# A change to a kernel

A Trainium2 kernel in raw Bass. Each change is traced through the code before it is run; then its result is given, and at the end why.

## The inputs

From the reference program:

~~~python
kernel_name = 'mk_gps_d1_gnn_r16_367c94'
~~~

The reference program's inputs, by name, type and shape:

~~~text
x: float32 [6250, 256]
src: int32 [100000]
dst: int32 [100000]
edge_weight: float32 [100000]
L0_gnn_W: float32 [256, 256]
L0_gnn_b: float32 [256]
L0_gnn_gamma: float32 [256]
L0_gnn_beta: float32 [256]
L0_mix_Wq: float32 [256, 256]
L0_mix_Wkv: float32 [512, 256]
L0_mix_Wproj: float32 [256, 256]
L0_mix_bproj: float32 [256]
L0_ffn_gate_w: float32 [256, 16]
L0_ffn_gate_b: float32 [16]
L0_ffn_w1: float32 [16, 256, 512]
L0_ffn_b1: float32 [16, 512]
L0_ffn_w2: float32 [16, 512, 256]
L0_ffn_b2: float32 [16, 256]
L0_ffn_gamma: float32 [256]
L0_ffn_beta: float32 [256]
~~~

## The kernel

This version passes the check below. Parts that the changes do not touch are left out, as marked.

~~~python
import math
from contextlib import ExitStack
import numpy as np
import concourse.bass as bass
from concourse import mybir
N = 6250
E = 100000
D = 256
P = 128
NT = 49
NP = NT * P
LASTN = N - 48 * P
G = 98
GE = 1024
PAD = G * GE - E
M = 80
RT = 8
RC = RT * P
EXP = 16
CAP = 6528
DROWS = EXP * CAP + P
AROWS = NP + P
ROW = 258
NI = 113
RS = 5
def spread(edges):
    p = min(max(edges / E, 0.0), 1.0)
    return 7.0 * math.sqrt(E * p * (1 - p)) / (E / N)
def plan():
    last = []
    for t in range(NT):
        hi = min(P * (t + 1), N)
        g = 0
        while g < G - 1:
# ... lines 35 to 37 left out
            g += 1
        last.append(g)
    lo, hi, need = [], [], []
    for g in range(G):
        lo.append(P * sum(1 for t in range(NT) if last[t] < g))
        start = GE * g - PAD
        top = start / E * N + spread(start) + M + 8
        tl = min(NT - 1, max(int(math.ceil(top / P)) - 1, 0))
        need.append(tl)
        hi.append(min(P * (tl + 1), NP) - M)
    for g in range(G):
        hi[g] = max(hi[g], lo[g])
    return last, lo, hi, need
LAST, LO, HI, NEED = plan()
class Sem:
    def __init__(self, handle):
        self.handle = handle
        self.count = 0
def build(nc, A, out):
    f32 = mybir.dt.float32
    f16 = mybir.dt.float16
    bf16 = mybir.dt.bfloat16
    i32 = mybir.dt.int32
    u32 = mybir.dt.uint32
    ALU = mybir.AluOpType
    ACT = mybir.ActivationFunctionType
    AX = mybir.AxisListType
    SP, POOL, SC, V, PE = nc.sync, nc.gpsimd, nc.scalar, nc.vector, nc.tensor
    ctx = ExitStack()
    def sb(name, shape, dt):
        return ctx.enter_context(nc.sbuf_tensor(name, shape, dt))
    def dram(name, shape, dt):
        return nc.dram_tensor(name, shape, dt, kind="Internal").ap()
    queue = {"sp": [], "pool": [], "act": [], "dve": [], "pe": []}
    sems = {}
    def sem(name):
        if name not in sems:
            sems[name] = Sem(ctx.enter_context(nc.semaphore("k_" + name)))
        return sems[name]
    def emit(eng, method, args, kw, w, s, by):
        tok = None
        if s is not None:
            q = sem(s)
            q.count += by
            tok = (q, q.count)
            s = q
        queue[eng].append((method, args, kw, [x for x in w if x is not None], s, by))
        return tok
    def dve(method, *args, w=(), s=None, **kw):
        return emit("dve", method, args, kw, w, s, 1)
    def act(method, *args, w=(), s=None, **kw):
        return emit("act", method, args, kw, w, s, 1)
    def pe(method, *args, w=(), s=None, **kw):
        return emit("pe", method, args, kw, w, s, 1)
    def pool(method, *args, w=(), s=None, **kw):
        return emit("pool", method, args, kw, w, s, 1)
    def dma(eng, o, i, w=(), s=None):
        m = {"sp": SP, "act": SC, "pool": POOL}[eng].dma_start
        return emit(eng, m, (o, i), {}, w, s, 16)
    def call(eng, fn, w=(), s=None, by=1):
        return emit(eng, fn, (), {}, w, s, by)
    big = sb("big", [P, 32768], f32)
    big16 = big[:, :].bitcast(f16)
    RA, RB, RCC = 0, NT * 256, 2 * NT * 256
    xa = big[:, RA:RA + NT * 256].rearrange("p (t c) -> p t c", c=256)
    xb = big[:, RB:RB + NT * 256].rearrange("p (t c) -> p t c", c=256)
    yhl = big16[:, 2 * RB:2 * RB + NT * 512].rearrange("p (t c) -> p t c", c=512)
    degrow = big[0:2, RCC:RCC + NP + M]
    wslot = big16.rearrange("p (e c) -> p e c", c=4096)
    rawslot = big[:, :].rearrange("p (e c) -> p e c", c=2048)
    acc = sb("acc", [P, 2, RC + M], f32)
    src = sb("src", [P, G * 8], i32)
    loc = sb("loc", [P, G * 8], f16)
    w12 = sb("w12", [P, 2, G * 8], f16)
    ring = sb("ring", [P, RS, 4, 512], f16)
    oh = sb("oh", [P, 2, 3, 2, M, 4], f16)
    offs = sb("offs", [1, 2, 100], i32)
    flag = sb("flag", [1, 4], i32)
    ident = sb("ident", [P, P], f32)
    ident16 = sb("ident16", [P, P], f16)
    halfi = sb("halfi", [P, P], f32)
    tri = sb("tri", [P, P], f16)
    ones16 = sb("ones16", [P, P], f16)
    iota = sb("iota", [P, M, 4], f16)
    wq = sb("wq", [P, 2, 256], f32)
    wg = sb("wg", [P, 2, 256], f32)
    gw = sb("gw", [P, 2, EXP], f32)
    mm_ = sb("mm", [P, 2, 256], f32)
    ks = sb("ks", [P, 2, P], f32)
    rows3 = sb("rows3", [P, 2, 256], f32)
    bank = sb("bank", [48, 1296], bf16)
    sel = sb("sel", [48, EXP], bf16)
    sel32 = sb("sel32", [48, EXP + 3], f32)
    iota16 = sb("iota16", [P, EXP], u32)
    tokid = sb("tokid", [P, NT], i32)
    tailt = sb("tailt", [P, EXP], f32)
    head = sb("head", [1, EXP], f32)
    stat = sb("stat", [P, 6, NT], f32)
    tinyv = sb("tinyv", [P, 2], f32)
    join = sb("join", [1, 4], f32)
    pscr = sb("pscr", [1, 1], f32)
    seen_tail = sb("seen_tail", [1, EXP], f32)
    misc = sb("misc", [P, 5504], f32)
    misc16 = misc[:, :].bitcast(f16)
    miscf = [0]
    def cut(n):
        a = miscf[0]
        miscf[0] += n
        return misc[:, a:a + n]
    xbuf = [cut(256) for _ in range(2)]
    xtb = [cut(256) for _ in range(2)]
    eb, rb, qb = cut(256), cut(256), cut(256)
    hb, ub, zb = cut(256), cut(256), cut(256)
    t1b, ztb = eb, ub
    rowb = [cut(260) for _ in range(2)]
    small = [cut(96) for _ in range(1)][0]
    itemb = miscf[0]
    itrow = [cut(260) for _ in range(3)]
    izt = [cut(256).bitcast(f16) for _ in range(1)]
    ih = [cut(512).bitcast(f16) for _ in range(1)]
    iy = [cut(256) for _ in range(2)]
    assert miscf[0] - itemb >= 2048 and miscf[0] <= 5504, (miscf[0], itemb)
    isml = sb("isml", [1, 4, 64], f32)
    imax = sb("imax", [1, 4, 8], u32)
    ioff = sb("ioff", [1, 4, 4], i32)
    gmax = sb("gmax", [P, 8], f32)
    gidx = sb("gidx", [P, 8], u32)
    gm = sb("gm", [P, 2, EXP], f16)
    slot = sb("slot", [P, 2], i32)
    pb = [ctx.enter_context(nc.psum_tensor(f"pb{i}", [P, 512], f32)) for i in range(8)]
    ytab = dram("ytab", [NP, 512], f16)
    xtd = dram("xtd", [P, NT * 256], f32)
    accd0 = dram("accd0", [P, NT * 256], f32)
    disp = dram("disp", [DROWS, ROW], f32)
    accd = dram("accd", [AROWS, 256], f32)
    zd = dram("zd", [NP, 256], f32)
    x3 = A["x_pt"].rearrange("p (t c) -> p t c", c=256)
    ringf = ring[:, :, :, :].rearrange("p a b c -> p (a b c)").bitcast(f32)
    dsti = ringf[:, 0:784].bitcast(i32)
    wf = ringf[:, 784:1568]
    tmp = ringf[:, 1568:2352]
    tmp2 = ringf[:, 2352:3136]
    basei = ringf[:, 3136:3234].bitcast(i32)
    lohi = ringf[:, 3234:3430]
    good = ringf[:, 3430:3528]
    cnts = ringf[:, 3528:3626]
    basef = ringf[:, 3626:3724]
    dstf = misc[:, 0:784]
    sw16 = misc16[:, 2 * 784:4 * 784].rearrange("p (a c) -> p a c", a=2)
    t_dst = dma("sp", dsti, A["dstT"], s="ld_dst")
    t_w = dma("act", wf, A["wT"], s="ld_w")
    dma("sp", basei, A["gbase"], s="ld_base")
    t_base = dma("sp", lohi, A["lohi"], s="ld_base")
    t_iota = dma("act", iota[:, :, :], A["iota"], s="ld_iota")
    dma("act", ones16[:, :], A["ones16"], s="ld_iota")
    t_iota = dma("act", ident[:, :], A["ident"], s="ld_iota")
    xtok = []
    for i in range(7):
        xtok.append(dma("sp", xa[:, 7 * i:7 * i + 7, :], x3[:, 7 * i:7 * i + 7, :], s=f"ld_x{i}"))
    t_src = dma("act", src[:, :], A["srcT"], s="ld_src")
    wkv = misc[:, 1568:2592].rearrange("p (h c) -> p h c", h=2)
    wpj = misc[:, 2592:3104].rearrange("p (h c) -> p h c", h=2)
    vb = [misc[:, 3104 + 264 * i:3104 + 264 * i + 264].rearrange("p (h c) -> p h c", h=2) for i in range(2)]
    kb = [misc[:, 3632 + 256 * i:3632 + 256 * i + 256] for i in range(2)]
    ke = [misc[:, 4144 + 256 * i:4144 + 256 * i + 256] for i in range(2)]
    kr = [misc[:, 4656 + 256 * i:4656 + 256 * i + 256] for i in range(2)]
    bmask = misc[:, 5168:5296]
    ctm = misc[:, 5296:5424]
    t_wkv = dma("act", wkv, A["WkvT"], s="ld_wkv")
    for o, n in ((wpj, "WprojT"), (bmask, "bmask"), (wq[:, :, :], "WqT"), (wg[:, :, :], "Wg"),
                 (gw[:, :, :], "gw"), (ident16[:, :], "ident16"), (halfi[:, :], "halfi"), (tri[:, :], "tri"),
                 (rows3[:, :, :], "rows3"), (sel32[:, :], "sel"), (iota16[:, :], "iota16"), (tokid[:, :], "tokid"),
                 (tailt[:, :], "tail0"), (head[:, :], "tail0r"), (tinyv[:, :], "lastv")):
        t_cst = dma("act", o, A[n], s="ld_cst")
    braw = acc[0:48, :, :].rearrange("p a b -> p (a b)")[:, 0:1296]
    bmk = isml[:, :, :]
    t_bank = dma("act", braw, A["biasraw"], s="ld_bank")
    i_ps = pool(POOL.memset, pscr[:, :], 0.0, s="pscr")
    call("act", lambda e: e.preload_act_table_set("natural_log_exp_and_others"))
    i_v = dve(V.memset, vb[0][:, :, 128:130], 1.0, s="vone")
    i_v = dve(V.memset, vb[1][:, :, 128:130], 1.0, s="vone")
    i_deg = dve(V.memset, degrow, 0.0, s="deg0")
    g8 = lambda a: a.rearrange("p (g k) -> p g k", k=8)
    bc8 = lambda a: a.unsqueeze(2).to_broadcast([P, G, 8])
    a0 = dve(V.tensor_copy, basef, basei, w=[t_base], s="ed")
    a1 = dve(V.tensor_copy, dstf, dsti, w=[t_dst], s="ed")
    a2 = dve(V.tensor_tensor, cnts, basef, lohi[:, 0:G], ALU.max, w=[a0], s="ed")
# ... lines 225 to 244 left out
    def window_regs(e, which, g, regs):
        if g % 4 == 0:
            n = min(4, G - g)
            e.reg_load(regs[:n], offs[0:1, which, g:g + n])
    regs = {}
    def get_regs(which):
        if which not in regs:
            regs[which] = [V.alloc_register(name=f"win{which}_{i}") for i in range(4)]
        return regs[which]
    def bounds(which, g):
        if which == 0:
            return LO[g], HI[g]
        return 0, RC - 1
    def window_add(which, g):
        def run(e):
            r = get_regs(which)
            window_regs(e, which, g, r)
            lo, hi = bounds(which, g)
            at = e.snap(r[g % 4], min_val=lo, max_val=hi)
            if which == 0:
                d = degrow[:, bass.ds(at, M)]
                return e.tensor_tensor(out=d, in0=d, in1=pb[g % 2][0:2, 0:M], op=ALU.add)
            d = acc[:, :, bass.ds(at, M)]
            s_ = pb[g % 2][:, 0:2 * M].rearrange("p (h m) -> p h m", h=2)
            return e.tensor_tensor(out=d, in0=d, in1=s_, op=ALU.add)
        return run
    def onehot(g, weighted, free):
        b = g % 2
        lg = loc[:, 8 * g:8 * g + 8].rearrange("p (j k) -> p j k", j=2).unsqueeze(2).to_broadcast([P, 2, M, 4])
        io = iota[:, :, :].unsqueeze(1).to_broadcast([P, 2, M, 4])
        return dve(V.tensor_tensor, oh[:, b, 0], io, lg, ALU.is_equal, w=[free], s="oh0")
    def onehot_w(g, part, eq, free):
        b = g % 2
        wp = w12[:, part, 8 * g:8 * g + 8].rearrange("p (j k) -> p j k", j=2).unsqueeze(2).to_broadcast([P, 2, M, 4])
        return dve(V.tensor_tensor, oh[:, b, 1 + part], oh[:, b, 0], wp, ALU.mult, w=[eq, free], s=f"oh{1 + part}")
    T = {}
    def seq(*gens):
        for g in gens:
            yield from g
    def par(lots):
        live = [[g, n] for g, n in lots]
        while live:
            for it in list(live):
                for _ in range(it[1]):
                    try:
                        next(it[0])
                    except StopIteration:
                        live.remove(it)
                        break
            yield
    def drive(g):
        for _ in g:
            pass
    def deg_groups():
        eqs, mms, adds = {}, {}, {}
        for g in range(G + 1):
            if g < G:
                eqs[g] = onehot(g, False, mms.get(g - 2)) if g else dve(
                    V.tensor_tensor, oh[:, 0, 0], iota[:, :, :].unsqueeze(1).to_broadcast([P, 2, M, 4]),
                    loc[:, 0:8].rearrange("p (j k) -> p j k", j=2).unsqueeze(2).to_broadcast([P, 2, M, 4]),
                    ALU.is_equal, w=[a8, t_iota], s="oh0")
                for j in range(2):
                    for k in range(4):
                        c = 8 * g + 4 * j + k
                        mms[g] = pe(PE.matmul, pb[g % 2][0:2, 0:M], w12[:, :, c], oh[:, g % 2, 0, j, :, k],
                                    start=(j + k == 0), stop=(j * 4 + k == 7),
                                    w=[eqs[g], adds.get(g - 2), a17] if j + k == 0 else [],
                                    s="degmm" if j * 4 + k == 7 else None)
            yield
            if g:
                adds[g - 1] = call("dve", window_add(0, g - 1), w=[mms[g - 1], adds.get(g - 2), i_deg, a7], s="degadd")
            yield
        T["degadd"] = adds[G - 1]
# ... lines 318 to 320 left out
    def newton(v, y, a, b, w, s):
        n0 = dve(V.tensor_tensor, a, y, y, ALU.mult, w=w, s=s)
        n1 = dve(V.tensor_tensor, a, a, v, ALU.mult, w=[n0], s=s)
        n2 = dve(V.tensor_scalar, a, a, -0.5, 1.5, ALU.mult, ALU.add, w=[n1], s=s)
        return dve(V.tensor_tensor, b, y, a, ALU.mult, w=[n2], s=s)
    xn_tok = {}
    def ln_x():
        fr = None
        for i in range(7):
            r = slice(7 * i, 7 * i + 7)
            for j in range(7):
                b0 = dve(V.bn_stats, bns[:, j, :], xa[:, 7 * i + j, :], w=[xtok[i], fr], s="lx")
                yield
                b1 = dve(V.bn_aggr, mv[:, j, :], bns[:, j, :], w=[b0], s="lx")
            c_ = dve(V.tensor_copy, mean[:, r], mv[:, :, 0], w=[b1], s="lx")
            b2 = dve(V.tensor_scalar, vv[:, r], mv[:, :, 1], 1e-5, None, ALU.add, w=[b1], s="lx")
            b3 = act(SC.activation, tA[:, r], vv[:, r], ACT.Ln, w=[b2], s="lxa")
            b4 = act(SC.activation, tB[:, r], tA[:, r], ACT.Exp, scale=-0.5, w=[b3], s="lxa")
            yield
            n0 = dve(V.tensor_tensor, tA[:, r], tB[:, r], tB[:, r], ALU.mult, w=[b4], s="lx")
            yield
            n1 = dve(V.tensor_tensor, tA[:, r], tA[:, r], vv[:, r], ALU.mult, w=[n0], s="lx")
            yield
            n2 = dve(V.tensor_scalar, tA[:, r], tA[:, r], -0.5, 1.5, ALU.mult, ALU.add, w=[n1], s="lx")
            yield
            n3 = dve(V.tensor_tensor, rstd[:, r], tB[:, r], tA[:, r], ALU.mult, w=[n2], s="lx")
            yield
            n4 = dve(V.scalar_tensor_tensor, nm[:, r], mean[:, r], -1.0, rstd[:, r], ALU.mult, ALU.mult, w=[n3, c_], s="lx")
            fr = b1
            for j in range(7):
                t = 7 * i + j
                xn_tok[t] = act(SC.activation, xa[:, t, :], xa[:, t, :], ACT.Identity, bias=nm[:, t:t + 1],
                                scale=rstd[:, t:t + 1], w=[n4, b1], s="xn")
                yield
    xt_tok, xst = {}, {}
    def attn_sums():
        kfree, ctxm = {}, {}
        for t in range(NT):
            while t not in xn_tok:
                yield
            n = LASTN if t == NT - 1 else P
            for h in range(2):
                tp = pe(PE.transpose, pb[2][:, h * 128:h * 128 + 128], xa[:, t, h * 128:h * 128 + 128], ident[:, :],
                        w=[xn_tok[t], xt_tok.get(t - 1), t_iota], s="atp")
            xt_tok[t] = act(SC.activation, xb[:, t, :], pb[2][:, 0:256], ACT.Copy, w=[tp], s="axt")
            T["xn_tp", t] = tp
            yield
            kv = pb[3 + t % 2]
            for h in range(2):
                m_ = pe(PE.matmul, kv[:, :], xb[:, t, h * 128:h * 128 + 128], wkv[:, h, :], start=(h == 0), stop=(h == 1),
                        w=[xt_tok[t], t_wkv, kfree.get(t - 2)], s="akv")
            b = t % 2
            e0 = act(SC.activation, ke[b], kv[:, 0:256], ACT.Exp, w=[m_, T.get(("k2", t - 2))], s="ake")
            r0 = act(SC.activation, kr[b], kv[:, 0:256], ACT.Relu, w=[m_], s="ake")
            v0 = act(SC.activation, vb[b][:, :, 0:128], kv[:, 256:512].rearrange("p (h c) -> p h c", h=2), ACT.Copy,
                     w=[m_, ctxm.get(t - 2)], s="ake")
            kfree[t] = v0
            yield
            k2 = dve(V.scalar_tensor_tensor, kb[b], ke[b], 1.0, kr[b], ALU.min, ALU.add, w=[r0, ctxm.get(t - 2), p0], s="ak2")
            T["k2", t] = k2
            for h in range(2):
                ctxm[t] = pe(PE.matmul, pb[5 + h][:, 0:130], kb[b][0:n, h * 128:h * 128 + 128], vb[b][0:n, h, 0:130],
                             start=(t == 0), stop=(t == NT - 1), w=[k2, v0, i_v], s="actx")
            if t % 7 == 6:
                i = t // 7
                xst[i] = dma("sp", xtd[:, 7 * i * 256:(7 * i + 7) * 256], big[:, RB + 7 * i * 256:RB + (7 * i + 7) * 256],
                             w=[xt_tok[t]], s=f"st_xt{i}")
            yield
        T["ctx"] = ctxm[NT - 1]
    def attn_mats():
        kfr = None
        for h in range(2):
            m0 = dve(V.tensor_tensor, ctm, pb[5 + h][:, 0:128], bmask, ALU.mult, w=[T["ctx"], t_cst, kfr], s="am")
            m1 = dve(V.tensor_scalar, ks[:, h, :], bmask, pb[5 + h][:, 128:129], None, ALU.mult, w=[T["ctx"]], s="am")
            yield
            m2 = pe(PE.transpose, pb[2][:, 0:128], ctm, ident[:, :], w=[m0, xt_tok[NT - 1], T.get("mevac")], s="amp")
            yield
            m3 = dve(V.tensor_copy, kb[0][:, 0:128], pb[2][:, 0:128], w=[m2, T["ctx"], T.get("mmm")], s="am")
            T["mt"] = m3
            yield
            m4 = pe(PE.matmul, pb[2][:, 256:512], kb[0][:, 0:128], wpj[:, h, :], start=True, stop=True,
                    w=[m3, T.get("mevac")], s="amp")
            T["mmm"] = m4
            yield
            kfr = m5 = dve(V.tensor_copy, mm_[:, h, :], pb[2][:, 256:512], w=[m4], s="am")
            T["mevac"] = m5
        T["attn"] = m5
    def bias_bank():
        scl = ((0, 512, 16.0), (512, 768, 256.0), (1024, 1280, 0.5))
        tk = None
        for a, b, f in scl:
            tk = dve(V.tensor_scalar, braw[:, a:b], braw[:, a:b], f, None, ALU.mult, w=[t_bank], s="bb")
        msk = sel32[:, EXP:EXP + 3]
        dve(V.tensor_copy, sel[:, :], sel32[:, 0:EXP], w=[t_cst], s="bb")
        tm = dve(V.tensor_scalar, rows3[:, 1, :], rows3[:, 1, :], 0.5, None, ALU.mult, w=[t_cst], s="bb")
        q1 = hb[0:48, :]
        for a in range(0, 1296, 216):
            r = slice(a, a + 216)
            p1 = eb[0:48, 0:108].bitcast(bf16)
            p2 = eb[0:48, 108:216].bitcast(bf16)
            p3 = ub[0:48, 0:108].bitcast(bf16)
            rr = q1[:, 0:216]
            k0 = dve(V.tensor_copy, p1, braw[:, r], w=[tk], s="bb")
            yield
            k1 = dve(V.tensor_tensor, rr, braw[:, r], p1, ALU.subtract, w=[k0], s="bb")
            yield
            k2 = dve(V.tensor_copy, p2, rr, w=[k1], s="bb")
            yield
            k3 = dve(V.tensor_tensor, p3, rr, p2, ALU.subtract, w=[k2], s="bb")
            yield
            k4 = dve(V.tensor_scalar, rr, p1, msk[:, 0:1], None, ALU.mult, w=[tm, k3], s="bb")
            yield
            k5 = dve(V.scalar_tensor_tensor, rr, p2, msk[:, 1:2], rr, ALU.mult, ALU.add, w=[k4], s="bb")
            yield
            tk = dve(V.scalar_tensor_tensor, bank[:, r], p3, msk[:, 2:3], rr, ALU.mult, ALU.add, w=[k5], s="bb")
            yield
        T["bank"] = tk
    drive(par([(deg_groups(), 2), (ln_x(), 2), (attn_sums(), 1)]))
    F = {}
    for n in ("gena", "genb", "genc", "gend", "gene"):
        for ph in (0, 1):
            sem(n + str(ph))
    NB = 13
    s_iota = misc16[:, 2 * 3104:2 * 3104 + 512]
    s_oh = [misc16[:, 2 * 3104 + 512 * (1 + i):2 * 3104 + 512 * (2 + i)] for i in range(2)]
    s_off = misc[:, 3872:3885]
    s_dl = misc[:, 3888:3901]
    s_w = misc16[:, 2 * 3904:2 * 3904 + 2]
    s_wf = misc[:, 3908:3910]
    s_idx = misc[:, 3912:3913].bitcast(i32)
    s_g = misc16[:, 2 * 3920:2 * 3920 + 512]
    def cw(b):
        return min(512, NP - 512 * b)
    def slow(ph, ready):
        sa, sbb, sc_, sd_, se_ = (sems[n + str(ph)].handle for n in ("gena", "genb", "genc", "gend", "gene"))
        def on_sp(e):
            f = e.value_load(flag[0:1, 0:1], min_val=0, max_val=1)
            with e.If(f):
                e.dma_start(s_iota, A["iota512"]).then_inc(sa, 16)
                e.dma_start(s_off, A["off13"]).then_inc(sa, 16)
                e.wait_ge(sa, 32)
        def on_dve(e):
            f = e.value_load(flag[0:1, 0:1], min_val=0, max_val=1)
            with e.If(f):
                e.wait_ge(sa, 32)
                with e.Fori(0, G * 8) as i:
                    e.wait_ge(sc_, i * NB + 1)
                    e.tensor_scalar(s_dl, s_off, dstf[:, bass.ds(i, 1)], None, ALU.add).then_inc(sbb, 1)
                    e.tensor_copy(s_w, sw16[:, :, bass.ds(i, 1)].rearrange("p a b -> p (a b)")).then_inc(sbb, 1)
                    if ph:
                        e.tensor_copy(s_wf, sw16[:, :, bass.ds(i, 1)].rearrange("p a b -> p (a b)")).then_inc(sbb, 1)
                        e.tensor_copy(s_idx, src[:, bass.ds(i, 1)]).then_inc(sbb, 1)
                    nb_ = 4 if ph else 2
                    per = nb_ + NB * (3 if ph else 2)
                    e.wait_ge(sbb, i * per + nb_)
                    for b in range(NB):
                        c = cw(b)
                        if ph:
                            for j in range(2):
                                e.tensor_scalar(s_oh[j][:, 0:c], s_iota[:, 0:c], s_dl[:, b:b + 1], s_wf[:, j:j + 1],
                                                ALU.is_equal, ALU.mult).then_inc(sd_, 1)
                            e.wait_ge(sc_, i * NB + b + 2)
                            for h in range(2):
                                o_ = xa[:, 4 * b:4 * b + c // P, h * 128:h * 128 + 128]
                                e.tensor_tensor(out=o_, in0=o_,
                                                in1=pb[2 + h][:, 0:c].rearrange("p (t c) -> p t c", c=128),
                                                op=ALU.add).then_inc(sbb, 1)
                            e.tensor_copy(join[0:1, 1:2], flag[0:1, 0:1]).then_inc(sbb, 1)
                            e.wait_ge(sbb, i * per + nb_ + 3 * (b + 1))
                        else:
                            e.tensor_scalar(s_oh[0][:, 0:c], s_iota[:, 0:c], s_dl[:, b:b + 1], None,
                                            ALU.is_equal).then_inc(sd_, 1)
                            e.wait_ge(sc_, i * NB + b + 2)
                            o_ = degrow[:, 512 * b:512 * b + c]
                            e.tensor_tensor(out=o_, in0=o_, in1=pb[7][0:2, 0:c], op=ALU.add).then_inc(sbb, 1)
                            e.tensor_copy(join[0:1, 1:2], flag[0:1, 0:1]).then_inc(sbb, 1)
                            e.wait_ge(sbb, i * per + nb_ + 2 * (b + 1))
        def on_pe(e):
            f = e.value_load(flag[0:1, 0:1], min_val=0, max_val=1)
            with e.If(f):
                e.sem_inc(sc_, 1)
                with e.Fori(0, G * 8) as i:
                    nb_ = 4 if ph else 2
                    per = nb_ + NB * (3 if ph else 2)
                    if ph:
                        e.wait_ge(se_, i * 16 + 16)
                    for b in range(NB):
                        c = cw(b)
                        e.wait_ge(sbb, i * per + nb_ + (3 if ph else 2) * b)
                        if ph:
                            e.wait_ge(sd_, (i * NB + b + 1) * 2)
                            for h in range(2):
                                for q, (yp, wp) in enumerate(((0, 0), (1, 0), (0, 1))):
                                    m_ = e.matmul(pb[2 + h][:, 0:c], s_g[:, yp * 256 + h * 128:yp * 256 + h * 128 + 128],
                                                  s_oh[wp][:, 0:c], start=(q == 0), stop=(q == 2))
                            m_.then_inc(sc_, 1)
                        else:
                            e.wait_ge(sd_, i * NB + b + 1)
                            e.matmul(pb[7][0:2, 0:c], s_w, s_oh[0][:, 0:c], start=True, stop=True).then_inc(sc_, 1)
        def on_pool(e):
            f = e.value_load(flag[0:1, 0:1], min_val=0, max_val=1)
            with e.If(f):
                with e.Fori(0, G * 8) as i:
                    per = 4 + NB * 3
                    e.wait_ge(sc_, i * NB + 1)
                    e.wait_ge(sbb, i * per + 4)
                    e.tensor_tensor(out=pscr[:, :], in0=pscr[:, :], in1=pscr[:, :], op=ALU.add)
                    e.indirect_dma_start(s_g, None, ytab, bass.IndirectOffsetOnAxis(ap=s_idx, axis=0)).then_inc(se_, 16)
                    e.wait_ge(se_, i * 16 + 16)
        call("sp", on_sp, w=ready)
        call("dve", on_dve, w=ready)
        ready = ready + [i_ps]
        call("pe", on_pe, w=ready)
        if ph:
            call("pool", on_pool, w=ready)
        return dve(V.tensor_copy, join[0:1, 2:3], flag[0:1, 0:1], s="join")
    drive(attn_mats())
    j0 = slow(0, [T["degadd"], a15, T["attn"], t_ed])
    ones2 = sb("ones2", [2, 1], f32)
    o2 = dve(V.memset, ones2[:, :], 1.0, s="ones2")
    for t in range(NT):
        dm = pe(PE.matmul, pb[7][:, t:t + 1], degrow[:, t * P:t * P + P], ones2[:, :], start=True, stop=True,
                w=[j0, o2], s="dgt")
    dg = sb("dg", [P, 4, NT], f32)
    deg, dinv, dup, ddn = (dg[:, i, :] for i in range(4))
    d0 = dve(V.tensor_scalar, deg, pb[7][:, 0:NT], 1.0, None, ALU.add, w=[dm], s="dgv")
    d1 = act(SC.activation, dup, deg, ACT.Ln, w=[d0], s="dga")
    d2 = act(SC.activation, ddn, dup, ACT.Exp, scale=-0.5, w=[d1], s="dga")
    d3 = newton(deg, ddn, dup, dinv, [d2], "dgv")
    d4 = dve(V.tensor_scalar, dup, dinv, 64.0, None, ALU.mult, w=[d3], s="dgv")
    t_dn = dve(V.tensor_scalar, ddn, dinv, 1.0 / 64, None, ALU.mult, w=[d3], s="dgv")
    ytoks, yst = {}, []
    for t in range(NT):
        ya = act(SC.activation, yhl[:, t, 0:256], xa[:, t, :], ACT.Copy, scale=dup[:, t:t + 1],
                 w=[d4, xst[t // 7], xn_tok[t]], s="yhi")
        ytoks[t] = dve(V.scalar_tensor_tensor, yhl[:, t, 256:512], xa[:, t, :], dup[:, t:t + 1], yhl[:, t, 0:256],
                       ALU.mult, ALU.subtract, w=[ya, d4], s="ylo")
        if t % 7 == 6:
            i = t // 7
            yst.append(dma("sp", ytab.rearrange("(t p) c -> p t c", p=P)[:, 7 * i:7 * i + 7, :], yhl[:, 7 * i:7 * i + 7, :],
                           w=[ytoks[t]], s=f"st_y{i}"))
    gat, gfree = {}, {}
    def gather(c):
        q = c // 4
        r = q % RS
        gat[q] = emit("pool", POOL.indirect_dma_start,
                      (ring[:, r, c % 4, :], None, ytab, bass.IndirectOffsetOnAxis(ap=src[:, c:c + 1], axis=0)), {},
                      yst + [t_src, t_ed, gfree.get(q - RS)], f"ga{r}", 16)
    FIRST = RS * 4
    for c in range(2, FIRST):
        gather(c)
    ytp, yev = {}, {}
    for t in range(NT):
        b = 2 + t % 2
        for h in range(2):
            for part in range(2):
                ytp[t] = pe(PE.matmul, pb[b][:, h * 128:h * 128 + 128],
                            yhl[:, t, part * 256 + h * 128:part * 256 + h * 128 + 128], ident16[:, :],
                            start=(part == 0), stop=(part == 1),
                            w=[ytoks[t], t_cst, yev.get(t - 2), T["attn"]], s="ytp")
        if t % 2:
            yev[t] = act(SC.activation, xa[:, t, :], pb[b][:, 0:256], ACT.Copy, w=[ytp[t], ytoks[t], T["xn_tp", t]], s="yeva")
        else:
            yev[t] = dve(V.tensor_copy, xa[:, t, :], pb[b][:, 0:256], w=[ytp[t], ytoks[t], T["xn_tp", t]], s="yevd")
    j1 = slow(1, [yev[NT - 1], yev[NT - 2], t_src] + yst)
    ast = []
    for i in range(7):
        ast.append(dma("sp", accd0[:, 7 * i * 256:(7 * i + 7) * 256], big[:, 7 * i * 256:(7 * i + 7) * 256],
                       w=[j1, yev[NT - 1], yev[NT - 2]], s=f"st_a{i}"))
    drive(bias_bank())
    m_ext = dve(V.memset, acc[:, :, :], 0.0, w=[T["bank"]], s="ext")
    slab = {}
    def load_slab(t):
        r = t % RT
        slab[t] = dma("sp", acc[:, :, r * P:r * P + P], accd0[:, t * 256:t * 256 + 256].rearrange("p (h c) -> p h c", h=2),
                      w=[ast[t // 7], T.get(("gnn", t - RT)), m_ext], s=f"slab{r}")
    for t in range(4):
        load_slab(t)
    nslab = [4]
    eqt, w1t, w2t, agg, addt = {}, {}, {}, {}, {}
    addt[-1] = m_ext
    def edge_steps(g):
        for r in range(16):
            if r == 0 and g == 0:
                prep(0, 0), prep(0, 1), prep(0, 2)
            if g + 1 < G and r in (3, 7, 11):
                prep(g + 1, (3, 7, 11).index(r))
            if r % 2 == 0:
                c = 8 * g + r // 2
                if c + FIRST - 0 < G * 8 and c >= 0:
                    T["next_gather"] = c
                products(g, r // 2)
                q = (8 * g + r // 2) // 4
                if (8 * g + r // 2) % 4 == 3:
                    for k in range(4):
                        cc = 4 * (q + RS) + k
                        if cc < G * 8:
                            pend.append(cc)
            if pend and r % 2 == 1:
                gather(pend.pop(0))
            if r == 6 and g > 0:
                add_group(g - 1)
            yield
    pend = []
    def prep(g, part):
        if part == 0:
            eqt[g] = onehot(g, True, None)
        else:
            (w1t if part == 1 else w2t)[g] = onehot_w(g, part - 1, eqt[g], agg.get(g - 2))
    def products(g, k8):
        c = 8 * g + k8
        q = c // 4
        j, k = k8 // 4, k8 % 4
        r = q % RS
        first, last = (k8 == (2 if g == 0 else 0)), (k8 == 7)
        if c < 2:
            return
        for h in range(2):
            for i, (yp, wp) in enumerate(((0, 0), (1, 0), (0, 1))):
                end = last and h == 1 and i == 2
                tk = pe(PE.matmul, pb[g % 2][:, h * M:h * M + M],
                        ring[:, r, k8 % 4, yp * 256 + h * 128:yp * 256 + h * 128 + 128],
                        oh[:, g % 2, 1 + wp, j, :, k], start=(first and h == 0 and i == 0), stop=(last and i == 2),
                        skip_group_check=True,
                        w=[gat[q], w1t[g], w2t[g], addt.get(g - 2)],
                        s=("agg" if end else ("rfree" if (h == 1 and i == 2 and c % 4 == 3) else None)))
                if h == 1 and i == 2 and c % 4 == 3:
# ... lines 648 to 650 left out
    def add_group(g):
        addt[g] = call("dve", window_add(1, g), w=[agg[g], addt[g - 1], slab[NEED[g]], slab[max(NEED[g] - 1, 0)]], s="add")
    wready = {}
    def stage_of(e):
        if e < 14:
            return rawslot[:, 14 + e % 2, :]
        return misc[:, itemb:itemb + 2048]
    def weights():
        started = {}
        used = {}
        def load(e):
            st = stage_of(e)
            prev = used.get(e - 2) if e < 14 else used.get(e - 1) if e == 15 else used.get(13)
            w = [prev, j1] + ast + yst
            dma("sp", st[:, 0:1024], A["w1p"][e], w=w, s=f"ld_wt{e % 2}")
            started[e] = dma("sp", st[:, 1024:2048], A["w2p"][e], w=w, s=f"ld_wt{e % 2}")
        load(0)
        load(1)
        for e in range(EXP):
# ... lines 670 to 673 left out
            for u in range(4):
# ... lines 675 to 679 left out
                else:
                    v_ = wslot[:, e, 2048 + (u - 2) * 1024:2048 + (u - 1) * 1024].rearrange("p (f q c) -> p f q c", f=2, q=2)
                    hi_o, lo_o = v_[:, :, 0, :], v_[:, :, 1, :]
                    rr = raw.rearrange("p (f c) -> p f c", f=2)
                h_ = act(SC.activation, hi_o, rr, ACT.Copy, scale=16.0, w=[started[e]] + ast + yst + [used.get(13), used.get(12)], s="whi")
                yield
                lo = dve(V.scalar_tensor_tensor, lo_o, rr, 16.0, hi_o, ALU.mult, ALU.subtract, w=[h_], s="wlo")
# ... lines 687 to 696 left out
    def load_tile(t):
        b = t % 2
        ld_t[t] = dma("sp", xtb[b], xtd[:, t * 256:t * 256 + 256], w=[xst[t // 7], T.get(("xt_free", t - 2)), j1, T["bank"]], s=f"lt{b}")
        ld_x[t] = dma("sp", xbuf[b], A["x_pt"][:, t * 256:t * 256 + 256], w=[T.get(("x_free", t - 2)), j1, T["bank"]], s=f"lx{b}")
# ... lines 701 to 719 left out
    scat = {}
    zst, zpst = {}, {}
    def token_tile(t):
        b = t % 2
        b0 = 0
        xt, xr = xtb[b], xbuf[b]
        QD, GZ, TP = pb[2], pb[3], pb[4]
# ... lines 727 to 787 left out
        yield
        k3 = dve(V.scalar_tensor_tensor, zb, ub, 0.0, GZ[:, 256:512], ALU.max, ALU.add, w=[k2, zm, T.get(("zst", t - 1))], s="tz")
        T["zfree"] = k3
        T["zst", t] = zst[t] = dma("sp", zd[t * P:t * P + P, :], zb, w=[k3], s="st_z")
        yield
        for _ in rs_chain(zb, "z", [k3], 16):
# ... lines 794 to 873 left out
    def pads(e):
        h = sems["padd"].handle
        rg = [e.alloc_register(name=f"pad{i}") for i in range(4)]
        for a in range(0, EXP, 4):
            e.reg_load(rg, offs[0:1, 0, a:a + 4])
            for i in range(4):
                at = e.snap(rg[i], min_val=(a + i) * CAP, max_val=(a + i) * CAP + 48 * P)
                e.dma_start(disp[bass.ds(at, 384), :].rearrange("(j p) c -> p j c", p=P),
                            padrow[:, 0:ROW].unsqueeze(1).to_broadcast([P, 3, ROW])).then_inc(h, 16)
        return None
    def item(k):
        b3, b4 = k % 3, k % 4
        IT, H, O = pb[5], pb[6], pb[7][:, 0:256]
        it = itrow[b3]
# ... lines 888 to 905 left out
        def load(e):
            at = e.value_load(ioff[0:1, b4, 0:1], min_val=0, max_val=EXP * CAP - P)
            return e.dma_start(it[:, 0:ROW], disp[bass.ds(at, P), :])
# ... lines 909 to 944 left out
        def layer2(e):
            ex = e.value_load(imax[0:1, b4, 0:1], min_val=0, max_val=EXP - 1)
            e.matmul(O, sel[:, bass.ds(ex, 1)].to_broadcast([48, P]), bank[:, 512:768], start=True, stop=False)
            last = None
            for f in range(4):
                for q, (wp, hp) in enumerate(((0, hh), (0, hl), (1, hh))):
                    o_ = 2048 + f * 512 + wp * 256
                    last = e.matmul(O, hp[:, f * 128:f * 128 + 128],
                                    wslot[:, bass.ds(ex, 1), o_:o_ + 256].rearrange("p a b -> p (a b)"),
                                    start=False, stop=(f == 3 and q == 2))
            return last
# ... lines 956 to 966 left out
    def cum(t):
        if t >= NT - 1:
            return 82
        return max(0, min(2 * t - 13, 3 * (t - 11)))
    class Lane:
        def __init__(self):
            self.gens = []
        def step(self, n=1):
            for _ in range(n):
                while self.gens:
                    try:
                        next(self.gens[0])
                        break
                    except StopIteration:
                        self.gens.pop(0)
    tiles, items, wlane = Lane(), [], Lane()
    wlane.gens.append(weights())
    nitem = [0]
    state = {"t": 0, "done": -1}
    def tile_wrap(t):
        load_tile(t) if t not in ld_t else None
        if t + 1 < NT:
            load_tile(t + 1)
        yield
        yield from token_tile(t)
        T["zdone", 0] = zpst[t - t % 2]
        T["zdone", 1] = zpst[t if t % 2 else max(t - 1, 0)]
        state["done"] = t
    live = []
    def step_items(limit):
        want = cum(state["done"]) if state["done"] >= 0 else 0
        if state["done"] >= NT - 1:
            want = NI
        while len(live) < limit and nitem[0] < want:
            live.append([item(nitem[0]), 0])
            nitem[0] += 1
            break
        for i, it in enumerate(list(live)):
            if i and it[1] + 9 > live_prev:
                live_prev = it[1]
                continue
            try:
                next(it[0])
                it[1] += 1
            except StopIteration:
                live.remove(it)
                it[1] = 10 ** 6
            live_prev = it[1]
    for g in range(G):
        while state["t"] < NT and LAST[state["t"]] < g - 1:
            tiles.gens.append(tile_wrap(state["t"]))
            state["t"] += 1
        while nslab[0] < NT and (nslab[0] <= max(NEED[g], NEED[min(g + 2, G - 1)])):
            if nslab[0] >= RT and ("gnn", nslab[0] - RT) not in T:
                tiles.step()
                continue
            load_slab(nslab[0])
            nslab[0] += 1
        es = edge_steps(g)
        for r in range(16):
            next(es)
            tiles.step(1)
            if len(tiles.gens) > 1 or g % 1 == 0:
                tiles.step(1)
            wlane.step()
            step_items(3)
    add_group(G - 1)
    while wlane.gens:
        wlane.step()
    while pend:
        gather(pend.pop(0))
    while state["t"] < NT:
        tiles.gens.append(tile_wrap(state["t"]))
        state["t"] += 1
    while tiles.gens or live or nitem[0] < NI:
        tiles.step(1)
        step_items(3)
    fa = big[:, 0:NT * 256].rearrange("p (t c) -> p t c", c=256)
    fz = big[:, NT * 256:2 * NT * 256].rearrange("p (t c) -> p t c", c=256)
    gbt = misc[:, itemb:itemb + 512].rearrange("p (a c) -> p a c", a=2)
    fin = [T["l2"], T["sadd", NI - 1], T["sadd", NI - 2]]
    t_gb = dma("act", gbt, A["rowsf"], w=fin, s="ld_wkv")
    accv = accd[0:NP, :].rearrange("(t p) c -> p t c", p=P)
    zv = zd.rearrange("(t p) c -> p t c", p=P)
    ftok = []
    for i in range(7):
        r = slice(7 * i, 7 * i + 7)
        ta = dma("sp", fa[:, r, :], accv[:, r, :], w=fin + [T["zpst", NT - 1], T["zpst", NT - 2]], s=f"ld_x{i}")
        tz = dma("act", fz[:, r, :], zv[:, r, :], w=fin + [T["zst", NT - 1]], s=f"st_y{i}")
        ftok.append((ta, tz))
    ofin = []
    for i in range(7):
        r = slice(7 * i, 7 * i + 7)
        ta, tz = ftok[i]
        n = 6 if i == 6 else 7
        for j in range(7):
            t = 7 * i + j
            zz = pool(POOL.tensor_tensor, out=fz[:, t, :], in0=fz[:, t, :], in1=gbt[:, 1, :], op=ALU.add, w=[tz, t_gb], s="fzb")
        fr = None
        for j in range(7):
            t = 7 * i + j
            b0 = dve(V.bn_stats, bns[:, j, :], fa[:, t, :], w=[ta, fr], s="lx")
        for j in range(7):
            b1 = dve(V.bn_aggr, mv[:, j, :], bns[:, j, :], w=[b0, T.get("fnm")], s="lx")
        b2 = dve(V.tensor_scalar, vv[:, r], mv[:, :, 1], 1e-5, None, ALU.add, w=[b1], s="lx")
        b3 = act(SC.activation, tA[:, r], vv[:, r], ACT.Ln, w=[b2], s="lxa")
        b4 = act(SC.activation, tB[:, r], tA[:, r], ACT.Exp, scale=-0.5, w=[b3], s="lxa")
        n3 = newton(vv[:, r], tB[:, r], tA[:, r], rstd[:, r], [b4], "lx")
        n4 = dve(V.scalar_tensor_tensor, nm[:, r], mv[:, :, 0], -1.0, rstd[:, r], ALU.mult, ALU.mult, w=[n3], s="lx")
        T["fnm"] = n4
        for j in range(7):
            t = 7 * i + j
            c0 = act(SC.activation, fa[:, t, :], fa[:, t, :], ACT.Identity, bias=nm[:, t:t + 1], scale=rstd[:, t:t + 1],
                     w=[n4, b0], s="xn")
            T["fap", t] = c0
        for j in range(7):
            t = 7 * i + j
            c1 = dve(V.tensor_tensor, fa[:, t, :], fa[:, t, :], gbt[:, 0, :], ALU.mult, w=[T["fap", t], t_gb], s="oh1")
            T["fmu", t] = c1
        for j in range(7):
            t = 7 * i + j
            c2 = dve(V.tensor_tensor, fa[:, t, :], fa[:, t, :], fz[:, t, :], ALU.add, w=[T["fmu", t], zz], s="oh2")
        if i < 6:
            ofin.append(dma("sp", out[7 * i * P:(7 * i + 7) * P, :].rearrange("(t p) c -> p t c", p=P), fa[:, r, :], w=[c2], s=f"st_xt{i}"))
        else:
            ofin.append(dma("sp", out[42 * P:48 * P, :].rearrange("(t p) c -> p t c", p=P), fa[:, 42:48, :], w=[c2], s=f"st_xt{i}"))
            ofin.append(dma("act", out[48 * P:N, :], fa[0:LASTN, 48, :], w=[c2], s="st_a0"))
    call("sp", lambda e: None, w=ofin + [t_trz])
    with ctx:
        blk = ctx.enter_context(nc.Block())
        def play(eng, e):
            seen = {}
            for method, args, kw, w, s, by in queue[eng]:
                for q, v in w:
                    if seen.get(id(q), 0) < v:
                        e.wait_ge(q.handle, v)
                        seen[id(q)] = v
                try:
                  if args or kw:
                    ins = method(*args, **kw)
                  else:
                    ins = method(e)
                except Exception:
                    print(eng, method, args, kw, s and [k for k in sems if sems[k] is s]); raise
                if s is not None and by:
                    ins.then_inc(s.handle, by)
        @blk.sync
        def _(e):
            play("sp", e)
        @blk.gpsimd
        def _(e):
            play("pool", e)
        @blk.scalar
        def _(e):
            play("act", e)
        @blk.vector
        def _(e):
            play("dve", e)
        @blk.tensor
        def _(e):
            play("pe", e)
def pack(inputs):
    f4 = np.float32
    g = {k: np.ascontiguousarray(v) for k, v in inputs.items()}
    x = np.zeros((NP, D), f4)
    x[:N] = g["x"]
    a = {"x_pt": x.reshape(NT, P, D).transpose(1, 0, 2).reshape(P, NT * D)}
    for name, key in (("srcT", "src"), ("dstT", "dst"), ("wT", "edge_weight")):
        v = np.zeros(G * GE, g[key].dtype)
        v[PAD:] = g[key]
        a[name] = v.reshape(G * 8, P).T
        if key == "dst":
            a["gbase"] = np.broadcast_to(v.reshape(G, GE)[:, 0], (P, G))
    half = lambda m: m.reshape(2, P, -1).transpose(1, 0, 2)
    a["WqT"] = half(g["L0_mix_Wq"].T)
    a["WkvT"] = half(g["L0_mix_Wkv"].T)
    a["WprojT"] = half(g["L0_mix_Wproj"].T)
    a["Wg"] = half(g["L0_gnn_W"])
    a["gw"] = half(g["L0_ffn_gate_w"])
    a["w1p"] = g["L0_ffn_w1"].reshape(EXP, 2, P, 512).transpose(0, 2, 1, 3).reshape(EXP, P, 1024)
    a["w2p"] = g["L0_ffn_w2"].reshape(EXP, 4, P, 256).transpose(0, 2, 1, 3).reshape(EXP, P, 1024)
    b = np.zeros((3, EXP, 1296), f4)
    b[:, :, 0:512] = g["L0_ffn_b1"]
    b[:, :, 512:768] = g["L0_ffn_b2"]
    b[:, 0, 768:1024] = g["L0_mix_bproj"]
    b[:, 0, 1024:1280] = g["L0_gnn_beta"]
    b[:, 0, 1280:1296] = g["L0_ffn_gate_b"]
    a["biasraw"] = b.reshape(48, 1296)
    a["rows3"] = np.broadcast_to(np.stack([g["L0_gnn_b"], g["L0_gnn_gamma"]]), (P, 2, 256))
    a["rowsf"] = np.broadcast_to(np.stack([g["L0_ffn_gamma"], g["L0_ffn_beta"]]), (P, 2, 256))
    eye = np.eye(P, dtype=f4)
    a["ident"] = eye
    a["ident16"] = eye.astype(np.float16)
    a["halfi"] = eye * f4(0.5)
    a["tri"] = np.triu(np.ones((P, P), np.float16), 1)
    a["ones16"] = np.ones((P, P), np.float16)
    a["iota"] = np.broadcast_to(np.arange(M, dtype=np.float16)[None, :, None], (P, M, 4))
    a["lohi"] = np.broadcast_to(np.array(LO + HI, f4), (P, 2 * G))
    a["sel"] = np.concatenate([np.tile(np.eye(EXP), (3, 1)), np.kron(np.eye(3), np.ones((16, 1)))], 1).astype(f4)
    a["iota16"] = np.broadcast_to(np.arange(EXP, dtype=np.uint32), (P, EXP))
    a["tokid"] = (np.arange(NT)[None, :] * P + np.arange(P)[:, None]).astype(np.int32)
    t0 = (np.arange(EXP) * CAP).astype(f4)
    a["tail0"] = np.broadcast_to(t0, (P, EXP))
    a["tail0r"] = t0[None]
    lv = np.zeros((P, 2), f4)
    lv[:LASTN, 0] = 1.0
    lv[LASTN:, 1] = EXP * CAP + np.arange(LASTN, P)
    a["lastv"] = lv
    a["trash"] = (NP + np.arange(P)).astype(np.int32)[:, None]
    a["iota512"] = np.broadcast_to(np.arange(512, dtype=np.float16), (P, 512))
    a["off13"] = np.broadcast_to(-512.0 * np.arange(13), (P, 13)).astype(f4)
    a["bmask"] = np.kron(np.eye(4), np.ones((32, 32))).astype(f4)
    return {k: np.ascontiguousarray(v) for k, v in a.items()}
def kernel(**inputs):
    import concourse.bacc as bacc
    from concourse.bass_utils import run_bass_kernel_spmd
    nc = bacc.Bacc("TRN2", target_bir_lowering=False, num_devices=1, dynamic_dma_scratch_size=4096)
    arrays, aps = {}, {}
    for name, v in pack({k: np.asarray(v) for k, v in inputs.items()}).items():
        arrays["in_" + name] = v
        aps[name] = nc.dram_tensor("in_" + name, v.shape, mybir.dt.from_np(v.dtype), kind="ExternalInput").ap()
    out = nc.dram_tensor("out_0", (N, D), mybir.dt.float32, kind="ExternalOutput").ap()
    build(nc, aps, out)
    r = run_bass_kernel_spmd(nc, [arrays], core_ids=[0])
    return r.results[0]["out_0"]
~~~

## The check

Each version is built for the chip and then run in the instruction-level simulator with its race detector on. The run must end, and the outputs must be finite and agree with the reference within bounds. A version can fail by a data race, a semaphore race, a deadlock, NaN or inf, wrong values, a read of memory that it has not written, or a refusal by the build. The simulator fills memory that was never written with NaN and refuses most reads of bytes that still belong to an earlier tile.

## Change 1, to the kernel above

~~~diff
--- before.py
+++ after.py
@@ -135,7 +135,7 @@
     stat = sb("stat", [P, 6, NT], f32)
     tinyv = sb("tinyv", [P, 2], f32)
     join = sb("join", [1, 4], f32)
-    pscr = sb("pscr", [1, 1], f32)
+    pscr = sb("pscr", [1, 2], f32)
     seen_tail = sb("seen_tail", [1, EXP], f32)
     misc = sb("misc", [P, 5504], f32)
     misc16 = misc[:, :].bitcast(f16)
@@ -437,7 +437,7 @@
         T["bank"] = tk
     drive(par([(deg_groups(), 2), (ln_x(), 2), (attn_sums(), 1)]))
     F = {}
-    for n in ("gena", "genb", "genc", "gend", "gene"):
+    for n in ("gena", "genb", "genc", "gend", "gene", "genf"):
         for ph in (0, 1):
             sem(n + str(ph))
     NB = 13
@@ -452,7 +452,7 @@
     def cw(b):
         return min(512, NP - 512 * b)
     def slow(ph, ready):
-        sa, sbb, sc_, sd_, se_ = (sems[n + str(ph)].handle for n in ("gena", "genb", "genc", "gend", "gene"))
+        sa, sbb, sc_, sd_, se_, sf_ = (sems[n + str(ph)].handle for n in ("gena", "genb", "genc", "gend", "gene", "genf"))
         def on_sp(e):
             f = e.value_load(flag[0:1, 0:1], min_val=0, max_val=1)
             with e.If(f):
@@ -520,11 +520,13 @@
         def on_pool(e):
             f = e.value_load(flag[0:1, 0:1], min_val=0, max_val=1)
             with e.If(f):
+                e.sem_inc(sf_, 1)
                 with e.Fori(0, G * 8) as i:
                     per = 4 + NB * 3
                     e.wait_ge(sc_, i * NB + 1)
                     e.wait_ge(sbb, i * per + 4)
-                    e.tensor_tensor(out=pscr[:, :], in0=pscr[:, :], in1=pscr[:, :], op=ALU.add)
+                    e.wait_ge(sf_, i + 1)
+                    e.tensor_tensor(out=pscr[:, 0:1], in0=pscr[:, 1:2], in1=pscr[:, 1:2], op=ALU.add).then_inc(sf_, 1)
                     e.indirect_dma_start(s_g, None, ytab, bass.IndirectOffsetOnAxis(ap=s_idx, axis=0)).then_inc(se_, 16)
                     e.wait_ge(se_, i * 16 + 16)
         call("sp", on_sp, w=ready)
@@ -558,7 +560,7 @@
         if t % 7 == 6:
             i = t // 7
             yst.append(dma("sp", ytab.rearrange("(t p) c -> p t c", p=P)[:, 7 * i:7 * i + 7, :], yhl[:, 7 * i:7 * i + 7, :],
-                           w=[ytoks[t]], s=f"st_y{i}"))
+                           w=[ytoks[t]], s="st_y"))
     gat, gfree = {}, {}
     def gather(c):
         q = c // 4
@@ -1052,7 +1054,7 @@
     for i in range(7):
         r = slice(7 * i, 7 * i + 7)
         ta = dma("sp", fa[:, r, :], accv[:, r, :], w=fin + [T["zpst", NT - 1], T["zpst", NT - 2]], s=f"ld_x{i}")
-        tz = dma("act", fz[:, r, :], zv[:, r, :], w=fin + [T["zst", NT - 1]], s=f"st_y{i}")
+        tz = dma("act", fz[:, r, :], zv[:, r, :], w=fin + [T["zst", NT - 1]], s=f"st_a{i}")
         ftok.append((ta, tz))
     ofin = []
     for i in range(7):
@@ -1090,7 +1092,7 @@
             ofin.append(dma("sp", out[7 * i * P:(7 * i + 7) * P, :].rearrange("(t p) c -> p t c", p=P), fa[:, r, :], w=[c2], s=f"st_xt{i}"))
         else:
             ofin.append(dma("sp", out[42 * P:48 * P, :].rearrange("(t p) c -> p t c", p=P), fa[:, 42:48, :], w=[c2], s=f"st_xt{i}"))
-            ofin.append(dma("act", out[48 * P:N, :], fa[0:LASTN, 48, :], w=[c2], s="st_a0"))
+            ofin.append(dma("act", out[48 * P:N, :], fa[0:LASTN, 48, :], w=[c2], s="st_y"))
     call("sp", lambda e: None, w=ofin + [t_trz])
     with ctx:
         blk = ctx.enter_context(nc.Block())
~~~

### Trace

1. The diff, hunk by hunk.
- `pscr` grows from `[1, 1]` to `[1, 2]` f32, 4 more bytes per partition.
- The name list gains `"genf"`, so `genf0` and `genf1` exist.
- `slow` unpacks a sixth handle, `sf_`.
- `on_pool` adds `e.sem_inc(sf_, 1)` before the loop and `e.wait_ge(sf_, i + 1)` in it. The add now reads `pscr[:, 1:2]`, writes `pscr[:, 0:1]` and increments `sf_`.
- The seven `ytab` stores move from `st_y0`..`st_y6` to one `st_y`.
- The final `tz` loads move from `st_y{i}` to `st_a{i}`.
- The last output store on the act queue moves from `st_a0` to `st_y`.

2. `pscr` bytes. Does anything write column 1 before it is read? `pool(POOL.memset, pscr[:, :], 0.0, s="pscr")` covers the whole tile, so both columns are zeroed. `ready = ready + [i_ps]` is passed to `call("pool", on_pool, w=ready)`, so Pool waits on the memset's completion before the branch. The operands are `[1, 1]` f32 in SBUF, legal for GpSimd. Closed by the `i_ps` wait.

3. `sf_` counts. `on_pool` is queued only `if ph`, so `genf0` is created and never used.
- Trip i=0: `sem_inc` gives 1, the wait asks 1, and the add raises it to 2.
- Trip i=1: the wait asks 2, which only the add of trip 0 can supply.
- Trip i=400: it asks 401, which is 1 plus 400 adds.
- Trip i=783: it asks 784, and the value ends at 785.

Could two increments be pending at one wait? Each add sits behind its own wait, so at most one is outstanding, and every value has one producer. The input column is never rewritten, and the write to column 0 follows the previous write through the wait. If the flag is 0, nothing runs. This place is sound.

4. Semaphore names. `sem()` creates names on demand. `genf0` and `genf1` add two; seven `st_y{i}` become one `st_y`. `st_a0`..`st_a6` already exist from the `accd0` stores. The total falls by four, so the limit on semaphores comes no nearer.

5. `tz` on `st_a{i}`. The first use is `ast[i]`, SP queue, token (st_a{i}, 16). The second is `tz`, act queue, token 32. Is the second increment ordered after the first and after its waiters? The printed `whi` activations on act carry `w=[started[e]] + ast + yst + ...`, so act has already seen 16 on every `st_a{i}`. Other waiters of 16 are the slab loads and weight loads, all long before `fin`. A wait for 16 that passes late is still met by the first store alone, since `tz` is issued only after act saw it. The 32 is then unique to `tz`. Closed by `+ ast + yst` on act, along with `fin`.

6. The last store on `st_y`. The seven stores bring the count to 7 × 16 = 112, and the act store makes 128. Act has waited for 112 through `yst` in `whi`, so this increment follows all seven. The SP closing call waits for 128. That end of the semaphore is ordered.

7. The seven stores themselves. In the loop, at t = 6, 13, 20, 27, 34, 41, 48:
`yst.append(dma("sp", ytab..., yhl[...], w=[ytoks[t]], s="st_y"))`.
`emit` does `q.count += by; tok = (q, q.count)`, so the tokens are (st_y, 16), 32, 48, 64, 80, 96, 112. The only wait of each store is `ytoks[t]`, a DVE token. Store 1 does not wait for store 0. After `ytoks[13]`, SP may issue store 1 while store 0 is still moving. Each store carries 128 × 7 × 512 × 2 = 917504 bytes.

8. Who waits, and at which values? `gather(c)` passes `yst + [t_src, t_ed, gfree.get(q - RS)]`. In `play`, each pair is emitted when `seen.get(id(q), 0) < v`. For the Pool queue's first gather, c=2, all seven tokens are on the same semaphore and increasing, so seven waits go out: `wait_ge(st_y, 16)`, 32, 48, 64, 80, 96, 112. No token is merged into the largest. `slow(1, ... + yst)` emits the same ladder on SP, DVE and PE; on Pool the values are already seen.

9. Can the wait for 16 be met by something other than store 0? The Trainium skill's DMA page states that up to 16 engines each post a +1 on their own, that completion is not FIFO per issuing engine, and that two DMAs in flight sharing one semaphore let a wait be satisfied early by the later one's completions. With store 0 at 10 of 16 and store 1 at 6 of 16, the value is 16 and the wait passes though store 0 has not landed. The same holds at 32, up to 96. So the six lower rungs have no single producer set: different increments can meet them.

10. Does the last rung repair it? `wait_ge(st_y, 112)` needs all seven full sixteens, and it is emitted before any gather from `ytab`. Nothing adds to `st_y` before act has seen 112. So the data in `ytab` is complete when read: no wrong value and no stale read follows. The fault, if counted, lies in the ambiguous waits at 16 to 96, not in the data.

11. Is that ladder a form already used on other shared semaphores? `ld_base`, `ld_iota` and `ld_cst` are shared by several DMAs, yet the printed waits use only the last token, `t_base`, `t_iota`, `t_cst`. `ga{r}` is waited through `gat[q]`, overwritten up to the fourth gather, and the next lap is held by `gfree`. `st_z` is shared, but `k3` waits for `zst` of t-1 before the next store is issued. `ld_x{i}`, `st_xt{i}` and `st_a{i}` use one name per transfer in flight. In the printed lines, only the new `st_y` has partial waits with several DMAs outstanding.

12. Left-out parts of `weights` and `token_tile` do not bear on this: the stores and the first gather's waits are fully printed.

13. Weighing. The Pool handshake is sound, the `st_a{i}` reuse is ordered, and the sum of `st_y` is right. What remains is the shared `st_y`, waited at 16, 32, ..., 96 while later stores may already be posting to it. A detector that judges semaphore waits by which increments can meet them should report it, at the gather or at a `slow` call, before any output is compared. The remaining chance of passing rests on the detector treating stores from one queue as ordered, or looking only at the final 112. The forecast is a semaphore race.

Verdict before the run: it fails with a semaphore race (chance of passing: 30 in 100).

### Result

The version failed with a semaphore race.

~~~text
SemaphoreRace: Pool (I-2725) waits for semaphore $160 k_st_y >= 16, which can be met by SP (I-97) (incremented it to 16) and also by SP (I-101) (incremented it to 48): on hardware the wait may pass after either.
~~~

## Trying a fix

Steps 8 and 9 found it: Pool (I-2725) is a waiter on the ladder, k_st_y >= 16, met by SP (I-97) at 16 or SP (I-101) at 48. The repair must leave waiters only the token 112, which needs all seven `ytab` stores.

~~~diff
--- before.py
+++ after.py
@@ -562,4 +562,5 @@
             yst.append(dma("sp", ytab.rearrange("(t p) c -> p t c", p=P)[:, 7 * i:7 * i + 7, :], yhl[:, 7 * i:7 * i + 7, :],
                            w=[ytoks[t]], s="st_y"))
+    del yst[:-1]
     gat, gfree = {}, {}
     def gather(c):
~~~

Every printed user of `yst` comes after the deletion, so each waits for 112, which no subset of the stores can reach. The final act store to 128 follows act's own wait for 112 in `whi`. The `st_a{i}` reuse is ordered in the same way, and `sf_` has one producer per value. No count or space changes. The remaining risk is a left-out line that indexes `yst`, or a second fault hidden by the first. Chance of passing: 90 in 100.

The patched version passed the check.

The pass confirms that waits at 112 alone satisfy the race detector; the patched version was not run on a chip. The patch removes the ambiguous waits, keeps every hunk of the change and gives up no overlap, since each ladder already ended at 112. For the same reason it only quiets the check: the data that each engine may read after its waits is ordered as it was in the failing version. "which no subset of the stores can reach" is too wide: all seven together reach 112, and no smaller set does. The left-out lines that the forecast feared raised nothing.

## Why change 1 failed

A wait at a running count is sound only if one set of increments can meet it. The Trainium skill's page on DMA gives the ground: completion is not FIFO per issuing engine, and two DMAs in flight on one semaphore can fill a wait early. Before the change, `s=f"st_y{i}"` gave each store its own semaphore. Only the checker objects to the failing version: each engine's ladder also ends with a wait at 112, so on a chip (not run) an early pass at 16 exposes nothing.

The trace in hindsight. The forecast before the run was right, and steps 7 to 9 decided it. The result settles the doubt left in step 13, whether stores issued from one queue would count as ordered: for this wait on their shared semaphore they do not. It also bears out step 10's total, since the patched version rests on 112 alone. That version keeps the new `sf_` handshake and the `st_a{i}` reuse, so step 5 closed its place rightly as far as the simulator goes, and so did step 3 if the run took the `flag` branch, which is not shown. Step 12 set the left-out lines aside, and the message needs none of them.

To carry over. When DMAs that may be in flight together are moved onto one semaphore, look at every wait on its running counts: only the total over all of them is unambiguous, and a list of per-transfer tokens leaves the partial waits in.
